# Cross-attention block followed by a top-2 mixture-of-experts feed-forward layer

A Trainium2 kernel in raw Bass, and a series of changes to it. Each change is traced through the code, then its result is given.

The kernel runs three phases: `attention` writes normalised rows to regions of `routed_in`, one region per expert, `experts` runs the feed-forward network, and `combine` gathers, weights and normalises the results. In `experts`, 72 slots of 128 rows are processed in order, and tables such as `owner`, `need` and `end_slot`, built by the vector engine, tell the engines which expert a slot uses and when an expert's slots are finished. Expert weights are split into high and low parts in a two-half ring: expert 0 by the scalar and vector engines, experts 1 to 7 by the Pool engine. SP loads `tile` and stores `y`, the tensor engine transposes and multiplies, the scalar engine applies Gelu, and the vector engine adds biases and forms low parts. Cross-engine order within a phase comes from counted semaphores such as `w1_ready`, `rT_ready`, `hT_ready` and `y_ready`.

## The inputs

The reference program's inputs, by name, type and shape:

~~~text
x: float32 [32, 128, 256]
ctx_768: float32 [32, 128, 192]
L0_xattn_Wq: float32 [256, 1024]
L0_xattn_Wk: float32 [192, 1024]
L0_xattn_Wv: float32 [192, 1024]
L0_xattn_Wo: float32 [1024, 256]
L0_xattn_bo: float32 [256]
L0_ffn_Wg: float32 [256, 8]
L0_ffn_bg: float32 [8]
L0_ffn_W1: float32 [8, 256, 1024]
L0_ffn_b1: float32 [8, 1024]
L0_ffn_W2: float32 [8, 1024, 256]
L0_ffn_b2: float32 [8, 256]
L0_ffn_gamma: float32 [256]
L0_ffn_beta: float32 [256]
~~~

## The kernel

This version passes the check below. Parts that the changes do not touch are left out, as marked.

~~~python
from contextlib import ExitStack
import concourse.bass as bass
from concourse import mybir
F32 = mybir.dt.float32
F32R = mybir.dt.float32r
BF16 = mybir.dt.bfloat16
I32 = mybir.dt.int32
U32 = mybir.dt.uint32
ALU = mybir.AluOpType
ACT = mybir.ActivationFunctionType
AX_X = mybir.AxisListType.X
P = 128
B, D, DC = 32, 256, 192
HEADS, DH = 16, 64
INNER = HEADS * DH
GB = 4
GT = GB * P
NG = B // GB
NM = INNER // P
KD = D // P
E, H = 8, 1024
KH = H // P
REGION = B * P + P
SLOTS = (2 * B * P + E * (P - 1)) // P + 1
RING = 2
WIDE = KD * H
TILE_BITS = 7
assert KD * H == KH * D and 1 << TILE_BITS == P
EPS = 1e-5
CELLS = 16
RSQRT_SEED = 0x5F3759DF
# ... lines 32 to 41 left out
ROUTING_STEPS = {0: ["z0", "z1"], 2: ["logits"], 4: ["rank"]}
FIRST, LATER, LAST = pair_bank_order(False), pair_bank_order(True), ["z0", "z1", "logits", "rank"]
# ... lines 44 to 52 left out
def is_first(g):
    return isinstance(g, int) and g == 0
def build(nc, x, ctx_in, Wq, Wk, Wv, Wo, bo, Wg, bg, W1, b1, W2, b2, gamma, beta, out):
    x2_dram = nc.dram_tensor("x2_dram", (B * P, D), F32).ap()
    z_dram = nc.dram_tensor("z_dram", (B * P, D), F32).ap()
    routed_in = nc.dram_tensor("routed_in", (E * REGION + P, D), F32).ap()
    routed_out = nc.dram_tensor("routed_out", (SLOTS * P, D), F32).ap()
    with ExitStack() as whole:
        def keep(name, shape, dt):
            return whole.enter_context(nc.sbuf_tensor(name, shape, dt))
# ... lines 63 to 71 left out
        combine(nc, x2_dram, z_dram, routed_out, gamma, beta, places_all, weights_all, cells, out)
def carry(eng, cell):
    return eng.tensor_tensor(cell[:, 0:1], cell[:, 1:2], cell[:, 1:2], ALU.add)
class Links:
    def __init__(self, eng, sem, before=0):
        self.eng, self.sem, self.before, self.n = eng, sem, before, 0
    def __call__(self, ins):
        self.n += 1
        ins.then_inc(self.sem, 1)
        self.eng.wait_ge(self.sem, self.before + self.n)
def rsqrt_and_shift(nc, link, mv, t, rstd, shift):
    v, a = t[:, 0:GB], t[:, GB:2 * GB]
# ... lines 84 to 95 left out
def attention(nc, x, ctx_in, Wq, Wk, Wv, Wo, bo, Wg, bg, x2_dram, z_dram, routed_in,
              ident, places_all, weights_all, chosen_sum, ones_b, cells):
    with ExitStack() as ctx:
        def sb(name, shape, dt=F32):
            return ctx.enter_context(nc.sbuf_tensor(name, shape, dt))
        def psum(name, shape):
            return ctx.enter_context(nc.psum_tensor(name, shape, F32))
        def sem(name):
            return ctx.enter_context(nc.semaphore(name))
# ... lines 105 to 163 left out
        block = ctx.enter_context(nc.Block())
        def take(eng, name, g):
            b, n = pair_bank(name, g)
            if not (isinstance(n, int) and n == 0):
                eng.wait_ge(free[b], n)
            return b
        def filled(eng, name, g):
            b, n = pair_bank(name, g)
            eng.wait_ge(full[b], n + 1)
            return b
        def drained(eng, name, g, taken=None):
            b, n = pair_bank(name, g)
            if b != taken:
                eng.wait_ge(free[b], n + 1)
        @block.sync
        def _(sp):
            def load_x(g):
                sp.dma_start(xin[:, :, :], x[bass.ds(g * GB, GB), :, :].rearrange("b p d -> p b d")).then_inc(x_in, 16)
            def load_c(g):
                src = ctx_in[bass.ds(g * GB, GB), :, :]
                sp.dma_start(cin[:, :, 0:DC], src.rearrange("b p d -> p b d")).then_inc(c_in, 16)
                sp.dma_start(cin[:, :, DC:2 * P], src[:, :, P:DC].rearrange("b p d -> p b d")).then_inc(c_in, 16)
            load_c(0)
            load_x(0)
            with sp.Fori(1, NG) as g:
                row = sp.snap(g * (GB * P) - GB * P)
                sp.wait_ge(cT_hi_ready, 2 * g)
                load_c(g)
                sp.wait_ge(x_used, g)
                load_x(g)
                sp.wait_ge(x2_ready, GB * g)
                sp.dma_start(x2_dram[bass.ds(row, GT), :].rearrange("(b p) d -> p b d", p=P), x2[:, :, :]).then_inc(x2_stored, 16)
                sp.wait_ge(z_ready, g)
                sp.dma_start(z_dram[bass.ds(row, GT), :].rearrange("(b p) d -> p b d", p=P), z[:, :, :]).then_inc(z_stored, 16)
            sp.wait_ge(x2_ready, GB * NG)
            last = (NG - 1) * GT
            sp.dma_start(x2_dram[last:last + GT, :].rearrange("(b p) d -> p b d", p=P), x2[:, :, :]).then_inc(x2_stored, 16)
            sp.wait_ge(z_ready, NG)
            sp.dma_start(z_dram[last:last + GT, :].rearrange("(b p) d -> p b d", p=P), z[:, :, :]).then_inc(z_stored, 16)
            sp.wait_ge(x2_stored, 16 * NG)
            sp.wait_ge(z_stored, 16 * NG)
        @block.gpsimd
        def _(pool):
            pool.memset(ident[:, :], 0.0).then_inc(const_step, 1)
            pool.memset(before[:, :], 1.0).then_inc(const_step, 1)
            pool.memset(cells[:, :, :], 0.0).then_inc(const_ready, 1)
            pool.memset(ones_b[:, :], 1.0).then_inc(const_ready, 1)
            pool.iota(expert_no[:, :], [[1, E]], base=0, channel_multiplier=0,
# ... lines 212 to 242 left out
            def scatter(g, picks):
                if picks[0][0] == 0:
                    pool.wait_ge(places_ready, g)
                    carry(pool, cells[:, 2, :])
                for b, k in picks:
                    pool.indirect_dma_start(
                        out=routed_in, out_offset=bass.IndirectOffsetOnAxis(ap=places[:, b, k:k + 1], axis=0),
                        in_=z[:, b, :], in_offset=None).then_inc(scattered, 16)
            def steps(g):
                for m in range(NM):
# ... lines 253 to 271 left out
        def _(act):
            def halves(n):
                return stage[:, n % 2, 0:INNER], stage[:, n % 2, INNER:2 * INNER]
            act.dma_start(stage[:, 0, 0:INNER], Wv[0:P, :]).then_inc(w_in[0], 16)
            act.dma_start(stage[0:DH, 0, INNER:], Wv[P:DC, :]).then_inc(w_in[0], 16)
            act.dma_start(stage[DH:P, 0, INNER:], Wv[P:DC, :]).then_inc(w_in[0], 16)
            act.dma_start(stage[:, 1, 0:INNER], Wk[0:P, :]).then_inc(w_in[1], 16)
            act.dma_start(stage[0:DH, 1, INNER:], Wk[P:DC, :]).then_inc(w_in[1], 16)
            act.dma_start(stage[DH:P, 1, INNER:], Wk[P:DC, :]).then_inc(w_in[1], 16)
            act.dma_start(bo_all[:, :], bo.rearrange("(a n) -> a n", a=1).to_broadcast([P, D])).then_inc(small_in, 16)
            act.dma_start(bg_all[:, :], bg.rearrange("(a n) -> a n", a=1).to_broadcast([P, E])).then_inc(small_in, 16)
            act.dma_start(wg[:, :, :], Wg.rearrange("(k p) e -> p k e", p=P)).then_inc(small_in, 16)
            for n, (hi, end) in enumerate(((wv_hi, wv_end), (wk_hi, wk_end))):
                act.wait_ge(w_in[n], 48)
                nc.scalar.activation(hi[:, :], halves(n)[0], ACT.Copy).then_inc(w_hi, 1)
                nc.scalar.activation(end[:, :], halves(n)[1], ACT.Copy).then_inc(w_hi, 1)
            act.wait_ge(w_ready, 1)
            act.dma_start(stage[:, 0, :].rearrange("p (k n) -> p k n", k=KD), Wq.rearrange("(k p) n -> p k n", p=P)).then_inc(w_in[2], 16)
            act.wait_ge(w_ready, 2)
            act.dma_start(stage[:, 1, :].rearrange("p (k n) -> p k n", k=NM), Wo.rearrange("(k p) n -> p k n", p=P)).then_inc(w_in[3], 16)
            act.wait_ge(w_in[2], 16)
            nc.scalar.activation(wq_hi[:, :, :].rearrange("p k n -> p (k n)"), stage[:, 0, :], ACT.Copy).then_inc(w_hi, 1)
            act.wait_ge(w_in[3], 16)
            nc.scalar.activation(wo_hi[:, :, :].rearrange("p k n -> p (k n)"), stage[:, 1, :], ACT.Copy).then_inc(w_hi, 1)
            def queries_keys(g, m):
                if not (is_first(g) and m < 2):
# ... lines 298 to 302 left out
            def group(g):
                gate = not is_first(g)
                for k, hi in enumerate((cT_hi, cT_end_hi)):
                    b = filled(act, f"c{k}", g)
                    nc.scalar.activation(hi[:, :], pair[:, b, :], ACT.Copy).then_inc(cT_hi_ready, 1)
                for j in range(2 * GB):
                    b = filled(act, f"v{j}", g)
# ... lines 310 to 330 left out
            def probs_out(g, m):
                for a in range(2):
                    act.wait_ge(t_full, g * (2 * NM) + 2 * m + a + 1)
                    nc.scalar.activation(probsT[:, m % 2, a, :, :], t_ps[:, a, :, :], ACT.Copy).then_inc(pT_ready, 1)
            def outputs_hi(g, m):
                b = filled(act, f"o{m}", g)
                if not is_first(g):
                    act.wait_ge(x2_ready, GB * g)
                nc.scalar.activation(oT_hi[:, m, :], pair[:, b, :], ACT.Copy).then_inc(oT_hi_ready, 1)
# ... lines 340 to 353 left out
        def _(dve):
            for n, (lo, hi, end) in enumerate(((wv_lo, wv_hi, wv_end), (wk_lo, wk_hi, wk_end))):
                dve.wait_ge(w_hi, 2 * n + 2)
                nc.vector.tensor_tensor(lo[:, :], stage[:, n, 0:INNER], hi[:, :].bitcast(F32), ALU.subtract)
                nc.vector.tensor_tensor(end[DH:P, :], stage[DH:P, n, INNER:], end[DH:P, :].bitcast(F32), ALU.subtract).then_inc(w_ready, 1)
            def late_weights():
                dve.wait_ge(w_hi, 5)
                nc.vector.tensor_tensor(wq_lo[:, :, :].rearrange("p k n -> p (k n)"), stage[:, 0, :],
                                        wq_hi[:, :, :].rearrange("p k n -> p (k n)").bitcast(F32), ALU.subtract).then_inc(w_ready, 1)
                dve.wait_ge(w_hi, 6)
                nc.vector.tensor_tensor(wo_lo[:, :, :].rearrange("p k n -> p (k n)"), stage[:, 1, :],
                                        wo_hi[:, :, :].rearrange("p k n -> p (k n)").bitcast(F32), ALU.subtract).then_inc(w_ready, 1)
            def statistics(link, src):
                for b in range(GB):
# ... lines 368 to 373 left out
            def norm1(g, link):
                dve.wait_ge(x_in, g * 16 + 16)
                if not is_first(g):
                    dve.wait_ge(x_used, g)
                statistics(link, xin)
                rsqrt_and_shift(nc, link, mv, tmp, rstd1[:, :], shift1[:, :]).then_inc(norm1_ready, 1)
            def norm2(g, link):
                dve.wait_ge(x2_ready, GB * g)
                if not (isinstance(g, int) and g == 1):
                    dve.wait_ge(z_ready, g - 1)
                statistics(link, x2)
                rsqrt_and_shift(nc, link, mv, tmp, rstd2[:, :], shift2[:, :]).then_inc(norm2_ready, 1)
            def outputs_lo(g, m):
                b = pair_bank(f"o{m}", g)[0]
                dve.wait_ge(oT_hi_ready, g * NM + m + 1)
                i = nc.vector.tensor_tensor(oT_lo[:, m, :], pair[:, b, :], oT_hi[:, m, :].bitcast(F32), ALU.subtract)
                i.then_inc(free[b], 1)
            def group(g, link):
# ... lines 392 to 410 left out
                for m in range(NM):
# ... lines 412 to 415 left out
                    for a in range(2):
                        link(nc.vector.tensor_reduce(row_max[:, a, :], s_ps[:, m % 2, a, :, :], AX_X, ALU.max))
                        nc.vector.tensor_tensor(probs[:, m % 2, a, :, :], s_ps[:, m % 2, a, :, :],
                                                row_max[:, a, :].unsqueeze(2).to_broadcast([P, GB, P]), ALU.subtract).then_inc(shifted, 1)
                        if a == 0 and m >= 2:
                            outputs_lo(g, m - 2)
# ... lines 422 to 437 left out
            def routing(g, m, link):
                if m == 2:
# ... lines 440 to 447 left out
                    link(i)
                    nc.vector.tensor_tensor(gap[:, :], best[:, :, 1], best[:, :, 0], ALU.subtract).then_inc(gap_ready, 1)
                    for t in range(GB):
                        i = nc.vector.max_index(best_at[:, t, :], best[:, t, :], logits[:, t, :])
# ... lines 452 to 492 left out
        def _(pe):
            mm, tr = nc.tensor.matmul, nc.tensor.transpose
            def three(out, a_hi, a_lo, b_hi, b_lo, start, stop):
                mm(out, a_hi, b_hi, start=start, stop=False)
                mm(out, a_hi, b_lo, start=False, stop=False)
                return mm(out, a_lo, b_hi, start=False, stop=stop)
# ... lines 499 to 543 left out
            def project_out(g, t, ms):
                rows = slice(t * P, t * P + P)
                if 0 in ms:
                    pe.wait_ge(shifted, g * (2 * NM) + (2 * NM - 2 if t < 2 else 2 * NM))
                for m in ms:
                    if (t, m) in ((0, NM - 4), (0, NM - 3), (2, NM - 2), (0, NM - 1)):
# ... lines 550 to 641 left out
LINKS_PER_GROUP = 75
def experts(nc, W1, b1, W2, b2, routed_in, routed_out, ident, places_all, chosen_sum, ones_b, cells):
    with ExitStack() as ctx:
        def sb(name, shape, dt=F32):
            return ctx.enter_context(nc.sbuf_tensor(name, shape, dt))
        def psum(name, shape):
            return ctx.enter_context(nc.psum_tensor(name, shape, F32))
        def sem(name):
            return ctx.enter_context(nc.semaphore(name))
# ... lines 651 to 653 left out
        w1_first, w2_first = sb("w1_first", [P, WIDE]), sb("w2_first", [P, WIDE])
        b1_all, b2_all = sb("b1_all", [P, RING * H]), sb("b2_all", [P, RING * D])
        zeros = sb("zeros", [P, D])
        counts, tiles, ends = sb("counts", [P, E]), sb("tiles", [P, E]), sb("ends", [P, E])
        tiles_i = sb("tiles_i", [P, E], I32)
        slot_no, regions = sb("slot_no", [P, SLOTS]), sb("regions", [P, E])
        passed, passed_tiles = sb("passed", [P, SLOTS, E]), sb("passed_tiles", [P, SLOTS, E])
        slot_expert, tile_no = sb("slot_expert", [P, SLOTS]), sb("tile_no", [P, SLOTS])
        move, move_step = sb("move", [P, E]), sb("move_step", [P, E])
        place_in, moved, beyond = sb("place_in", [P, 2 * B]), sb("moved", [P, 2 * B]), sb("beyond", [P, 2 * B, E])
        slot_row, half = sb("slot_row", [P, SLOTS]), sb("half", [P, SLOTS], I32)
        x_row = sb("x_row", [P, SLOTS], I32)
        owner = sb("owner", [P, SLOTS], I32)
        need = sb("need", [P, SLOTS], I32)
        w_at = sb("w_at", [P, SLOTS], I32)
        b1_at, b2_at = sb("b1_at", [P, SLOTS], I32), sb("b2_at", [P, SLOTS], I32)
        end_slot = sb("end_slot", [P, E], I32)
        pad_row = sb("pad_row", [P, E], I32)
        tile = sb("tile", [P, 2, D])
        rT_hi, rT_lo = sb("rT_hi", [P, KD, P], F32R), sb("rT_lo", [P, KD, P], F32R)
        hid = sb("hid", [P, H])
        hT_hi, hT_lo = sb("hT_hi", [P, KH, P], F32R), sb("hT_lo", [P, KH, P], F32R)
        y = sb("y", [P, 2, D])
        h_ps, ht_ps = psum("h_ps", [P, 2, 512]), psum("ht_ps", [P, 2, 4, P])
        rt_ps, yo_ps, n_ps = psum("rt_ps", [P, 4, P]), psum("yo_ps", [P, 512]), psum("n_ps", [P, 512])
        no_ready, counted, chain = sem("no_ready"), sem("counted"), sem("table_chain")
        pads_ready, slots_ready = sem("pads_ready"), sem("slots_ready")
        padded, zeros_ready = sem("padded"), sem("zeros_ready")
        first_in, first_hi = [sem("first1_in"), sem("first2_in")], sem("first_hi")
        w1_in, w2_in, b_in, w_hi_done = sem("w1_in"), sem("w2_in"), sem("b_in"), sem("w_hi_done")
        w1_ready, w2_ready = sem("w1_ready"), sem("w2_ready")
        tile_in = [sem("tile0_in"), sem("tile1_in")]
        rt_full, rT_hi_ready, rT_ready = sem("rt_full"), sem("rT_hi_ready"), sem("rT_ready")
        h_full, h_biased, h_ready = sem("h_full"), sem("h_biased"), sem("h_ready")
        ht_full, hT_hi_ready, hT_ready = sem("ht_full"), sem("hT_hi_ready"), sem("hT_ready")
        yo_full, y_ready = sem("yo_full"), sem("y_ready")
        y_stored = [sem("y0_stored"), sem("y1_stored")]
        block = ctx.enter_context(nc.Block())
        def from_table(eng, table, s, top, least=0):
            return eng.value_load(table[0:1, bass.ds(s, 1)], min_val=least, max_val=top)
        @block.sync
        def _(sp):
            sp.dma_start(w1_first[:, :].rearrange("p (k h) -> p k h", k=KD), W1[0].rearrange("(k p) h -> p k h", p=P)).then_inc(first_in[0], 16)
            sp.dma_start(w2_first[:, :].rearrange("p (k d) -> p k d", k=KH), W2[0].rearrange("(k p) d -> p k d", p=P)).then_inc(first_in[1], 16)
            sp.wait_ge(zeros_ready, 1)
            sp.dma_start(routed_in[E * REGION:E * REGION + P, :], zeros[:, :]).then_inc(padded, 16)
            sp.wait_ge(pads_ready, 1)
            with sp.Fori(0, E) as e:
                row = from_table(sp, pad_row, e, E * REGION - P)
                sp.dma_start(routed_in[bass.ds(row, P), :], zeros[:, :]).then_inc(padded, 16)
            sp.wait_ge(slots_ready, 1)
            sp.wait_ge(padded, 16 * (E + 1))
            for s in range(2):
                row = from_table(sp, x_row, s, E * REGION)
                sp.dma_start(tile[:, s, :], routed_in[bass.ds(row, P), :]).then_inc(tile_in[s], 16)
            def load(s, j):
                row = from_table(sp, x_row, sp.snap(s + 2), E * REGION)
                sp.wait_ge(rt_full, s + 1)
                sp.dma_start(tile[:, j, :], routed_in[bass.ds(row, P), :]).then_inc(tile_in[j], 16)
            def store(s, j):
                row = s * P if isinstance(s, int) else sp.snap(s * P)
                sp.wait_ge(y_ready, s + 2)
                sp.dma_start(routed_out[bass.ds(row, P), :], y[:, j, :]).then_inc(y_stored[j], 16)
            load(0, 0)
            load(1, 1)
            with sp.Fori(0, SLOTS // 2 - 2) as i:
                for j in range(2):
                    s = sp.snap(i * 2 + j)
                    load(sp.snap(s + 2), j)
                    store(s, j)
            for s in range(SLOTS - 4, SLOTS):
                store(s, s % 2)
            sp.wait_ge(y_stored[0], 16 * (SLOTS // 2))
            sp.wait_ge(y_stored[1], 16 * (SLOTS // 2))
        @block.gpsimd
        def _(pool):
            def load_weights(e):
                one = bass.ds(e, 1)
                pool.dma_start(w1_stage[:, :].rearrange("p (k h) -> p k h", k=KD), W1[one, :, :].rearrange("a (k p) h -> p (a k) h", p=P)).then_inc(w1_in, 16)
                pool.dma_start(w2_stage[:, :].rearrange("p (k d) -> p k d", k=KH), W2[one, :, :].rearrange("a (k p) d -> p (a k) d", p=P)).then_inc(w2_in, 16)
            def load_biases(e, r):
                one = bass.ds(e, 1)
                pool.dma_start(b1_all[:, r * H:r * H + H], b1[one, :].to_broadcast([P, H])).then_inc(b_in, 16)
                pool.dma_start(b2_all[:, r * D:r * D + D], b2[one, :].to_broadcast([P, D])).then_inc(b_in, 16)
            load_weights(1)
            pool.memset(zeros[:, :], 0.0).then_inc(zeros_ready, 1)
            pool.iota(slot_no[:, :], [[1, SLOTS]], base=0, channel_multiplier=0,
                      allow_small_or_imprecise_dtypes=True).then_inc(no_ready, 1)
            pool.iota(regions[:, :], [[REGION, E]], base=0, channel_multiplier=0,
                      allow_small_or_imprecise_dtypes=True).then_inc(no_ready, 1)
            load_biases(0, 0)
            pool.wait_ge(b_in, 32)
            load_biases(1, 1)
            def split(e, r):
                at = slice(r * WIDE, r * WIDE + WIDE)
                for n, (hi, lo, stage, came, ready) in enumerate(((w1_hi, w1_lo, w1_stage, w1_in, w1_ready),
                                                                  (w2_hi, w2_lo, w2_stage, w2_in, w2_ready))):
                    pool.wait_ge(came, 16 * e)
                    carry(pool, cells[:, 5 + n, :])
                    pool.tensor_scalar(hi[:, at], stage[:, :], 1.0, 0.0, ALU.mult, ALU.add).then_inc(w_hi_done, 1)
                    pool.wait_ge(b_in, 32 * e + 32)
                    if isinstance(e, int) and e == 1:
                        pool.wait_ge(ready, 1)
                    pool.wait_ge(w_hi_done, 2 * e - 1 + n)
                    pool.tensor_tensor(lo[:, at], stage[:, :], hi[:, at].bitcast(F32), ALU.subtract).then_inc(ready, 1)
            def weights(e, r, more):
                done = from_table(pool, end_slot, pool.snap(e - RING) if not isinstance(e, int) else e - RING, SLOTS + 1, 1)
                pool.wait_ge(y_ready, done)
                carry(pool, cells[:, 7, :])
                load_biases(e, r)
                split(e, r)
                if more:
                    after(e)
            def after(e):
                pool.wait_ge(w1_ready, e + 1)
                pool.wait_ge(w2_ready, e + 1)
                load_weights(e + 1 if isinstance(e, int) else pool.snap(e + 1))
            split(1, 1)
            after(1)
            pool.wait_ge(slots_ready, 1)
            with pool.Fori(1, E // 2 - 1) as i:
                weights(pool.snap(i * 2), 0, True)
                weights(pool.snap(i * 2 + 1), 1, True)
            weights(E - 2, 0, True)
            weights(E - 1, 1, False)
        @block.scalar
        def _(act):
            for n, (hi, stage) in enumerate(((w1_hi, w1_first), (w2_hi, w2_first))):
                act.wait_ge(first_in[n], 16)
                nc.scalar.activation(hi[:, 0:WIDE], stage[:, :], ACT.Identity).then_inc(first_hi, 1)
            def high_inputs(s):
                act.wait_ge(rt_full, s + 1)
                nc.scalar.activation(rT_hi[:, :, :], rt_ps[:, 0:KD, :], ACT.Identity).then_inc(rT_hi_ready, 1)
            def high_hidden(s):
                for a in range(2):
                    act.wait_ge(ht_full, 2 * s + a + 1)
                    nc.scalar.activation(hT_hi[:, 4 * a:4 * a + 4, :], ht_ps[:, a, :, :], ACT.Identity).then_inc(hT_hi_ready, 1)
            def gelu(s):
                for a in range(2):
                    act.wait_ge(h_biased, 2 * s + a + 1)
                    nc.scalar.activation(hid[:, 512 * a:512 * a + 512], hid[:, 512 * a:512 * a + 512], ACT.Gelu).then_inc(h_ready, 1)
            high_inputs(0)
            gelu(0)
            high_inputs(1)
            high_hidden(0)
            with act.Fori(1, SLOTS - 1) as s:
                gelu(s)
                high_inputs(act.snap(s + 1))
                high_hidden(s)
            gelu(SLOTS - 1)
            high_hidden(SLOTS - 1)
        @block.vector
        def _(dve):
            link = Links(dve, chain)
            dve.wait_ge(counted, 1)
            link(nc.vector.tensor_copy(counts[:, :], n_ps[:, 0:E]))
            dve.wait_ge(no_ready, 2)
            nc.vector.tensor_tensor(pad_row[:, :], counts[:, :], regions[:, :], ALU.add).then_inc(pads_ready, 1)
            link(nc.vector.tensor_scalar(tiles_i[:, :], counts[:, :], float(P - 1), None, ALU.add))
            link(nc.vector.tensor_scalar(tiles_i[:, :], tiles_i[:, :], TILE_BITS, None, ALU.logical_shift_right))
            link(nc.vector.tensor_copy(tiles[:, :], tiles_i[:, :]))
            link(nc.vector.tensor_copy(ends[:, 0:1], tiles[:, 0:1]))
            for e in range(1, E):
                link(nc.vector.tensor_tensor(ends[:, e:e + 1], ends[:, e - 1:e], tiles[:, e:e + 1], ALU.add))
            nc.vector.tensor_scalar(end_slot[:, :], ends[:, :], 1.0, None, ALU.add).then_inc(y_ready, 1)
            link(nc.vector.tensor_tensor(passed[:, :, :], slot_no[:, :].unsqueeze(2).to_broadcast([P, SLOTS, E]),
                                         ends[:, :].unsqueeze(1).to_broadcast([P, SLOTS, E]), ALU.is_ge))
            nc.vector.tensor_reduce(slot_expert[:, :], passed[:, :, :], AX_X, ALU.add)
            link(nc.vector.tensor_tensor(passed_tiles[:, :, :], passed[:, :, :],
                                         tiles[:, :].unsqueeze(1).to_broadcast([P, SLOTS, E]), ALU.mult))
            link(nc.vector.tensor_reduce(tile_no[:, :], passed_tiles[:, :, :], AX_X, ALU.add))
            link(nc.vector.tensor_tensor(tile_no[:, :], slot_no[:, :], tile_no[:, :], ALU.subtract))
            link(nc.vector.tensor_scalar(tile_no[:, :], tile_no[:, :], float(P), None, ALU.mult))
            link(nc.vector.scalar_tensor_tensor(out=slot_row[:, :], in0=slot_expert[:, :], scalar=float(REGION),
                                                in1=tile_no[:, :], op0=ALU.mult, op1=ALU.add))
            nc.vector.tensor_scalar(x_row[:, :], slot_row[:, :], float(E * REGION), None, ALU.min)
            link(nc.vector.tensor_scalar(owner[:, :], slot_expert[:, :], float(E - 1), None, ALU.min))
            nc.vector.tensor_scalar(need[:, :], owner[:, :], 1.0, None, ALU.add)
            link(nc.vector.tensor_scalar(half[:, :], owner[:, :], RING - 1, None, ALU.bitwise_and))
            nc.vector.tensor_scalar(w_at[:, :], half[:, :], float(WIDE), None, ALU.mult)
            nc.vector.tensor_scalar(b1_at[:, :], half[:, :], float(H), None, ALU.mult)
            nc.vector.tensor_scalar(b2_at[:, :], half[:, :], float(D), None, ALU.mult).then_inc(slots_ready, 1)
            for n, (lo, hi, stage) in enumerate(((w1_lo, w1_hi, w1_first), (w2_lo, w2_hi, w2_first))):
                dve.wait_ge(first_hi, n + 1)
                nc.vector.tensor_tensor(lo[:, 0:WIDE], stage[:, :], hi[:, 0:WIDE].bitcast(F32), ALU.subtract).then_inc((w1_ready, w2_ready)[n], 1)
            dve.wait_ge(b_in, 64)
            dve.wait_ge(slots_ready, 1)
            def low_inputs(s):
                dve.wait_ge(rT_hi_ready, s + 1)
                nc.vector.tensor_tensor(rT_lo[:, :, :], rt_ps[:, 0:KD, :], rT_hi[:, :, :].bitcast(F32), ALU.subtract).then_inc(rT_ready, 1)
            def low_hidden(s):
                for a in range(2):
                    dve.wait_ge(hT_hi_ready, 2 * s + a + 1)
                    nc.vector.tensor_tensor(hT_lo[:, 4 * a:4 * a + 4, :], ht_ps[:, a, :, :],
                                            hT_hi[:, 4 * a:4 * a + 4, :].bitcast(F32), ALU.subtract).then_inc(hT_ready, 1)
            def bias_hidden(s):
                at = from_table(dve, b1_at, s, (RING - 1) * H)
                ats = [dve.snap(at + 512 * a) for a in range(2)]
                for a in range(2):
                    dve.wait_ge(h_full, 2 * s + a + 1)
                    nc.vector.tensor_tensor(hid[:, 512 * a:512 * a + 512], h_ps[:, a, :], b1_all[:, bass.ds(ats[a], 512)], ALU.add).then_inc(h_biased, 1)
            def outputs(s, j):
                at = from_table(dve, b2_at, s, (RING - 1) * D)
                if not (isinstance(s, int) and s < 2):
                    dve.wait_ge(y_stored[j], (s // 2) * 16 if isinstance(s, int) else s * 8 - 8 * j)
                dve.wait_ge(yo_full, s + 1)
                nc.vector.tensor_tensor(y[:, j, :], yo_ps[:, 0:D], b2_all[:, bass.ds(at, D)], ALU.add).then_inc(y_ready, 1)
            def step(s, j, more=True):
                bias_hidden(s)
                if more:
                    low_inputs(s + 1 if isinstance(s, int) else dve.snap(s + 1))
                if not (isinstance(s, int) and s == 0):
                    outputs(s - 1 if isinstance(s, int) else dve.snap(s - 1), 1 - j)
                low_hidden(s)
# ... lines 868 to 892 left out
        def _(pe):
            mm, tr = nc.tensor.matmul, nc.tensor.transpose
            mm(n_ps[:, 0:E], ones_b[:, :], chosen_sum[:, :], start=True, stop=True).then_inc(counted, 1)
            def three(out, a_hi, a_lo, b_hi, b_lo, start, stop):
                mm(out, a_hi, b_hi, start=start, stop=False)
                mm(out, a_hi, b_lo, start=False, stop=False)
                return mm(out, a_lo, b_hi, start=False, stop=stop)
            def transpose_inputs(s, j):
                pe.wait_ge(tile_in[j], (s // 2 + 1) * 16 if isinstance(s, int) else s * 8 + (16 - 8 * j))
                for k in range(KD):
                    i = tr(rt_ps[:, k, :], tile[:, j, k * P:k * P + P], ident[:, :])
                i.then_inc(rt_full, 1)
            def hidden(s):
                at = from_table(pe, w_at, s, (RING - 1) * WIDE)
                needed = from_table(pe, need, s, E, 1)
                ats = [pe.snap(at + 512 * n) for n in range(4)]
                pe.wait_ge(w1_ready, needed)
                pe.wait_ge(rT_ready, s + 1)
                for a in range(2):
                    if not (isinstance(s, int) and s == 0):
                        pe.wait_ge(h_biased, 2 * s + a - 1)
                    for k in range(KD):
                        cols = bass.ds(ats[2 * k + a], 512)
                        i = three(h_ps[:, a, :], rT_hi[:, k, :], rT_lo[:, k, :], w1_hi[:, cols], w1_lo[:, cols], k == 0, k == KD - 1)
                    i.then_inc(h_full, 1)
            def transpose_hidden(s):
                for a in range(2):
                    pe.wait_ge(h_ready, 2 * s + a + 1)
                    for k in range(4):
                        i = tr(ht_ps[:, a, k, :], hid[:, (4 * a + k) * P:(4 * a + k) * P + P], ident[:, :])
                    i.then_inc(ht_full, 1)
            def outputs(s):
                at = from_table(pe, w_at, s, (RING - 1) * WIDE)
                needed = from_table(pe, need, s, E, 1)
                ats = [pe.snap(at + D * k) for k in range(KH)]
                pe.wait_ge(w2_ready, needed)
                if not (isinstance(s, int) and s == 0):
                    pe.wait_ge(y_ready, s + 1)
                for k in range(KH):
                    if k % 4 == 0:
                        pe.wait_ge(hT_ready, 2 * s + 1 + k // 4)
                    cols = bass.ds(ats[k], D)
                    i = three(yo_ps[:, 0:D], hT_hi[:, k, :], hT_lo[:, k, :], w2_hi[:, cols], w2_lo[:, cols], k == 0, k == KH - 1)
                i.then_inc(yo_full, 1)
            def step(s, j):
                hidden(s)
                if not (isinstance(s, int) and s == SLOTS - 1):
                    transpose_inputs(s + 1 if isinstance(s, int) else pe.snap(s + 1), 1 - j)
                if not (isinstance(s, int) and s == 0):
                    outputs(s - 1 if isinstance(s, int) else pe.snap(s - 1))
                transpose_hidden(s)
            transpose_inputs(0, 0)
            pe.wait_ge(slots_ready, 1)
            step(0, 0)
            with pe.Fori(0, SLOTS // 2 - 1) as i:
                step(pe.snap(i * 2 + 1), 1)
                step(pe.snap(i * 2 + 2), 0)
            step(SLOTS - 1, 1)
            outputs(SLOTS - 1)
def combine(nc, x2_dram, z_dram, routed_out, gamma, beta, places_all, weights_all, cells, out):
    with ExitStack() as ctx:
        def sb(name, shape, dt=F32):
            return ctx.enter_context(nc.sbuf_tensor(name, shape, dt))
        def sem(name):
            return ctx.enter_context(nc.semaphore(name))
# ... lines 958 to 974 left out
        def _(sp):
            sp.dma_start(gamma_all[:, :], gamma.rearrange("(a n) -> a n", a=1).to_broadcast([P, D])).then_inc(params_in, 16)
            sp.dma_start(beta_all[:, :], beta.rearrange("(a n) -> a n", a=1).to_broadcast([P, D])).then_inc(params_in, 16)
            def load(g, j):
                row = g * GT if isinstance(g, int) else sp.snap(g * GT)
                if not isinstance(g, int):
                    sp.wait_ge(result_ready, g - 1)
                sp.dma_start(z[:, j, :, :], z_dram[bass.ds(row, GT), :].rearrange("(b p) d -> p b d", p=P)).then_inc(z_in[j], 16)
                sp.dma_start(x2[:, j, :, :], x2_dram[bass.ds(row, GT), :].rearrange("(b p) d -> p b d", p=P)).then_inc(x2_in[j], 16)
            def store(g, j):
                at = g * GB if isinstance(g, int) else sp.snap(g * GB)
                sp.wait_ge(result_ready, g + 1)
                sp.dma_start(out[bass.ds(at, GB), :, :].rearrange("b p d -> p b d"), result[:, j, :, :]).then_inc(out_stored[j], 16)
            load(0, 0)
            load(1, 1)
            with sp.Fori(1, NG // 2) as i:
                for j in range(2):
                    g = sp.snap(i * 2 + j)
                    before = sp.snap(g - 2)
                    load(g, j)
                    store(before, j)
            store(NG - 2, 0)
            store(NG - 1, 1)
            sp.wait_ge(out_stored[0], 16 * (NG // 2))
            sp.wait_ge(out_stored[1], 16 * (NG // 2))
        @block.gpsimd
        def _(pool):
            def gather(g, j):
                pool.wait_ge(rows_ready, g + 1)
                if not isinstance(g, int):
                    pool.wait_ge(summed, g - 1)
                    carry(pool, cells[:, 8 + j, :])
                for b in range(GB):
                    for k in range(2):
                        pool.indirect_dma_start(
                            out=y[:, j, b, k, :], out_offset=None, in_=routed_out,
                            in_offset=bass.IndirectOffsetOnAxis(ap=rows[:, j, b, k:k + 1], axis=0)).then_inc(y_in[j], 16)
            def add_beta(g, j):
                pool.wait_ge(params_in, 32)
                pool.wait_ge(x2_in[j], (g // 2 + 1) * 16 if isinstance(g, int) else g * 8 + (16 - 8 * j))
                pool.tensor_tensor(x2[:, j, :, :], x2[:, j, :, :], beta_all[:, :].unsqueeze(1).to_broadcast([P, GB, D]), ALU.add).then_inc(x2_beta_ready, 1)
            gather(0, 0)
            gather(1, 1)
            with pool.Fori(1, NG // 2) as i:
                gather(pool.snap(i * 2), 0)
                add_beta(pool.snap(i * 2 - 2), 0)
                gather(pool.snap(i * 2 + 1), 1)
                add_beta(pool.snap(i * 2 - 1), 1)
            add_beta(NG - 2, 0)
            add_beta(NG - 1, 1)
        @block.scalar
        def _(act):
            def group(g, j):
                act.wait_ge(norm_ready, g + 1)
                if not (isinstance(g, int) and g < 2):
                    act.wait_ge(result_ready, g - 1)
                for b in range(GB):
                    i = nc.scalar.activation(normed[:, j, b, :], r[:, j, b, :], ACT.Identity, scale=rstd[:, j, b:b + 1], bias=shift[:, j, b:b + 1])
                i.then_inc(normed_ready, 1)
            group(0, 0)
            group(1, 1)
            with act.Fori(1, NG // 2) as i:
                group(act.snap(i * 2), 0)
                group(act.snap(i * 2 + 1), 1)
        @block.vector
        def _(dve):
            def take_rows(g, j):
                at = g if isinstance(g, int) else dve.snap(g)
                nc.vector.tensor_copy(rows[:, j, :, :], places_all[:, bass.ds(at, 1), :, :].rearrange("p g t k -> p (g t) k")).then_inc(rows_ready, 1)
            def add_up(g, j, link):
                fixed = isinstance(g, int)
                if not (fixed and g < 2):
                    dve.wait_ge(normed_ready, g - 1)
                dve.wait_ge(z_in[j], (g // 2 + 1) * 16 if fixed else g * 8 + (16 - 8 * j))
                dve.wait_ge(y_in[j], (g // 2 + 1) * (32 * GB) if fixed else g * (16 * GB) + (32 - 16 * j) * GB)
                for k in range(2):
                    for b in range(GB):
                        w = weights_all[:, bass.ds(g, 1), b:b + 1, k:k + 1].rearrange("p g t k -> p (g t k)")
                        i = nc.vector.scalar_tensor_tensor(out=r[:, j, b, :], in0=y[:, j, b, k, :], scalar=w,
                                                           in1=(z if k == 0 else r)[:, j, b, :], op0=ALU.mult, op1=ALU.add)
                    link(i)
                for b in range(GB):
                    i = nc.vector.bn_stats(stats[:, b, :], r[:, j, b, :])
                i.then_inc(summed, 1)
                dve.wait_ge(summed, g + 1)
                carry(nc.vector, cells[:, 10, :])
                for b in range(GB):
                    i = nc.vector.bn_aggr(mv[:, b, :], stats[:, b, :])
                link(i)
            def scale(g, j, link):
                rsqrt_and_shift(nc, link, mv, tmp, rstd[:, j, :], shift[:, j, :]).then_inc(norm_ready, 1)
            def finish(g, j, link):
                if not (isinstance(g, int) and g < 2):
                    dve.wait_ge(out_stored[j], g * 8 - 8 * j)
                dve.wait_ge(x2_beta_ready, g + 1)
                dve.wait_ge(normed_ready, g + 1)
                link(nc.vector.tensor_tensor(normed[:, j, :, :], normed[:, j, :, :], gamma_all[:, :].unsqueeze(1).to_broadcast([P, GB, D]), ALU.mult))
                nc.vector.tensor_tensor(result[:, j, :, :], normed[:, j, :, :], x2[:, j, :, :], ALU.add).then_inc(result_ready, 1)
            def step(g, j, link, ahead=True):
                add_up(g, j, link)
                if ahead:
                    take_rows(g + 2, j)
                if not (isinstance(g, int) and g == 0):
                    finish(g - 1 if isinstance(g, int) else dve.snap(g - 1), 1 - j, link)
                scale(g, j, link)
            take_rows(0, 0)
            take_rows(1, 1)
            dve.wait_ge(params_in, 32)
            link = Links(dve, chain)
            step(0, 0, link)
            step(1, 1, link)
            step(2, 0, link)
            with dve.Fori(1, NG // 2 - 2) as i:
                link = Links(dve, chain, i * (2 * STEP_LINKS) + (STEP_LINKS - 1))
                step(dve.snap(i * 2 + 1), 1, link)
                step(dve.snap(i * 2 + 2), 0, link)
                assert link.n == 2 * STEP_LINKS
            link = Links(dve, chain, (NG - 3) * STEP_LINKS - 1)
            step(NG - 3, 1, link)
            step(NG - 2, 0, link, False)
            step(NG - 1, 1, link, False)
            finish(NG - 1, 1, link)
STEP_LINKS = 16
_INS = ["x", "ctx_768", "L0_xattn_Wq", "L0_xattn_Wk", "L0_xattn_Wv", "L0_xattn_Wo", "L0_xattn_bo", "L0_ffn_Wg",
        "L0_ffn_bg", "L0_ffn_W1", "L0_ffn_b1", "L0_ffn_W2", "L0_ffn_b2", "L0_ffn_gamma", "L0_ffn_beta"]
def kernel(**inputs):
# ... lines 1101 to 1105 left out
    for name in _INS:
        a = _np.ascontiguousarray(inputs[name])
        arrays[f"in_{name}"] = a
        args.append(nc.dram_tensor(f"in_{name}", a.shape, mybir.dt.from_np(a.dtype), kind="ExternalInput").ap())
    args.append(nc.dram_tensor("out_0", (B, P, D), F32, kind="ExternalOutput").ap())
# ... lines 1111 to 1114 left out
~~~

## The check

Each version is built for the chip and then run in the instruction-level simulator with its race detector on. The run must end, and the outputs must be finite and agree with the reference within bounds. A version can fail by a data race (a PSUM bank conflict among them), a semaphore race, a deadlock, NaN or inf, wrong values, a read of memory that it has not written, or a refusal by the build. The simulator fills memory that was never written with NaN and refuses most reads of bytes that still belong to an earlier tile.

## Change 1, to the kernel above

~~~diff
--- before.py
+++ after.py
@@ -904,9 +904,9 @@
                 i.then_inc(rt_full, 1)
             def hidden(s):
                 at = from_table(pe, w_at, s, (RING - 1) * WIDE)
-                needed = from_table(pe, need, s, E, 1)
+                expert = from_table(pe, owner, s, E - 1)
                 ats = [pe.snap(at + 512 * n) for n in range(4)]
-                pe.wait_ge(w1_ready, needed)
+                pe.wait_ge(w1_ready, expert)
                 pe.wait_ge(rT_ready, s + 1)
                 for a in range(2):
                     if not (isinstance(s, int) and s == 0):
@@ -923,11 +923,11 @@
                     i.then_inc(ht_full, 1)
             def outputs(s):
                 at = from_table(pe, w_at, s, (RING - 1) * WIDE)
-                needed = from_table(pe, need, s, E, 1)
+                expert = from_table(pe, owner, s, E - 1)
                 ats = [pe.snap(at + D * k) for k in range(KH)]
-                pe.wait_ge(w2_ready, needed)
+                pe.wait_ge(w2_ready, expert)
                 if not (isinstance(s, int) and s == 0):
-                    pe.wait_ge(y_ready, s + 1)
+                    pe.wait_ge(y_ready, s)
                 for k in range(KH):
                     if k % 4 == 0:
                         pe.wait_ge(hT_ready, 2 * s + 1 + k // 4)
~~~

The change makes `hidden` and `outputs` on the tensor engine read `owner` instead of `need` for their `w1_ready` and `w2_ready` waits, and lowers the `y_ready` wait in `outputs` to `s`. Two things are to be checked: whether a count of `owner` covers the split of the slot's own expert, and whether a `y_ready` of `s` covers the reading of `yo_ps` for slot `s - 1`.

The vector engine makes the first increment of `w1_ready`, after expert 0's subtraction. Pool then adds one per `split`, and `pool.wait_ge(ready, 1)` holds its first until the vector engine's is in. Expert `e` is therefore split at count `e + 1`, while `pe.wait_ge(w1_ready, expert)` asks for `e`. For expert 1 the vector engine alone meets the wait. `w_at` is then 2048, and the matmul reads the half of `w1_hi` that `pool.tensor_scalar(hi[:, at], ...)` in `split(1, 1)` may still be writing. The waits on `rT_ready` and `h_biased` come from the vector engine, whose printed waits on Pool's work (`no_ready` at 2, `b_in` at 64) concern instructions ahead of `split(1, 1)`. This is a data race on `w1_hi`.

`y_ready` holds one increment from `end_slot` plus one per slot, so `s` does not count slot `s - 1`. The `hT_ready` wait at `2 * s + 1` does cover it: `low_hidden(s)` follows the vector engine's `outputs(s - 1, ...)`, and the Trainium skill's TensorE page calls that queue strict FIFO. `w2_ready` is equally short, a second fault, but `outputs(s)` is issued one step after `hidden(s)`.

Verdict: it fails with a data race.

Result: the version failed with a data race.

~~~text
RaceCondition: Single-core race (core 0)
READ(w1_hi) without proper synchronization with prior op WRITE(w1_hi) which is Pool instruction #311, but this READ is only synchronized with Pool instructions through #305.
Prior Instruction I-3189 :  PL TensorScalarPtr out=[dt.float32r@w1_hi_set+2048:[[4096, 128], [1, 2048]]] in=[dt.float32@w1_stage_set:[[2048, 128], [1, 2048]], 1, 0] op0=AluOpType.mult reverse0=False op1=AluOpType.add reverse1=False apply_transpose=False is_tensor_scalar_addr=False is_scalar_tensor_tensor=False is_tensor_tensor_scan=False negate_second_output=False  update:S[w_hi_done]++1
[cut]
~~~

## Change 2, to the kernel above

This one passes the check and is taken as given; some later changes start from it.

~~~diff
--- before.py
+++ after.py
@@ -679,7 +679,7 @@
         no_ready, counted, chain = sem("no_ready"), sem("counted"), sem("table_chain")
         pads_ready, slots_ready = sem("pads_ready"), sem("slots_ready")
         padded, zeros_ready = sem("padded"), sem("zeros_ready")
-        first_in, first_hi = [sem("first1_in"), sem("first2_in")], sem("first_hi")
+        first_in, first_hi, first_ready = [sem("first1_in"), sem("first2_in")], sem("first_hi"), sem("first_ready")
         w1_in, w2_in, b_in, w_hi_done = sem("w1_in"), sem("w2_in"), sem("b_in"), sem("w_hi_done")
         w1_ready, w2_ready = sem("w1_ready"), sem("w2_ready")
         tile_in = [sem("tile0_in"), sem("tile1_in")]
~~~

## Change 3, to the kernel above

~~~diff
--- before.py
+++ after.py
@@ -712,7 +712,7 @@
                 sp.dma_start(tile[:, j, :], routed_in[bass.ds(row, P), :]).then_inc(tile_in[j], 16)
             def store(s, j):
                 row = s * P if isinstance(s, int) else sp.snap(s * P)
-                sp.wait_ge(y_ready, s + 2)
+                sp.wait_ge(y_ready, s + 1)
                 sp.dma_start(routed_out[bass.ds(row, P), :], y[:, j, :]).then_inc(y_stored[j], 16)
             load(0, 0)
             load(1, 1)
@@ -749,24 +749,20 @@
                 for n, (hi, lo, stage, came, ready) in enumerate(((w1_hi, w1_lo, w1_stage, w1_in, w1_ready),
                                                                   (w2_hi, w2_lo, w2_stage, w2_in, w2_ready))):
                     pool.wait_ge(came, 16 * e)
-                    carry(pool, cells[:, 5 + n, :])
                     pool.tensor_scalar(hi[:, at], stage[:, :], 1.0, 0.0, ALU.mult, ALU.add).then_inc(w_hi_done, 1)
                     pool.wait_ge(b_in, 32 * e + 32)
-                    if isinstance(e, int) and e == 1:
-                        pool.wait_ge(ready, 1)
                     pool.wait_ge(w_hi_done, 2 * e - 1 + n)
                     pool.tensor_tensor(lo[:, at], stage[:, :], hi[:, at].bitcast(F32), ALU.subtract).then_inc(ready, 1)
             def weights(e, r, more):
-                done = from_table(pool, end_slot, pool.snap(e - RING) if not isinstance(e, int) else e - RING, SLOTS + 1, 1)
+                done = from_table(pool, end_slot, pool.snap(e - RING) if not isinstance(e, int) else e - RING, SLOTS)
                 pool.wait_ge(y_ready, done)
-                carry(pool, cells[:, 7, :])
                 load_biases(e, r)
                 split(e, r)
                 if more:
                     after(e)
             def after(e):
-                pool.wait_ge(w1_ready, e + 1)
-                pool.wait_ge(w2_ready, e + 1)
+                pool.wait_ge(w1_ready, e)
+                pool.wait_ge(w2_ready, e)
                 load_weights(e + 1 if isinstance(e, int) else pool.snap(e + 1))
             split(1, 1)
             after(1)
~~~

The change lowers the `y_ready` wait in `store` and the waits in `after` by one, shifts the `end_slot` bounds down by one, and removes from `split` and `weights` the `carry` calls and the first `ready` wait. Two things are to be checked: whether `y_ready` at `s + 1` means `y` holds slot `s`, and whether `after` lets `load_weights` overwrite `w1_stage` and `w2_stage` only once `split` has read them.

`y_ready` still receives one increment from the `end_slot` instruction and one per slot, so `s + 1` counts slots 0 to `s - 1`, and `store(s, j)` may read `y` before slot `s` is there. `after(1)` asks `w1_ready` and `w2_ready` for 1, which the vector engine's expert 0 increments satisfy, so `load_weights(2)` may overwrite `w2_stage` while `split(1, 1)` reads it. Both waits are too low.

A third place is met before either. `w1_ready` is incremented by the vector engine for expert 0 and by Pool in `split(1, 1)`. With `pool.wait_ge(ready, 1)` gone, Pool's waits there (`w1_in` at 16, `b_in` at 64, `w_hi_done` at 1) all concern its own DMAs and instructions, so nothing puts its increment second. For a slot of expert 0 `needed` is 1, and `pe.wait_ge(w1_ready, needed)` can pass on either increment: a semaphore race.

`hidden(0)` precedes the transposes of slot 2, whose `rt_full` of 3 lets SP reach `store(0, 0)`. Pool's `w1_ready` increment stands ahead of `after(1)` in its program.

Verdict: it fails with a semaphore race.

Result: the version failed with a semaphore race.

~~~text
SemaphoreRace: PE (I-3840) waits for semaphore $154 w1_ready >= 1, which can be met by DVE (I-3475) (incremented it to 1) and also by Pool (I-3191) (incremented it to 2): on hardware the wait may pass after either.
~~~

## Change 4, on top of change 2

~~~diff
--- before.py
+++ after.py
@@ -664,7 +664,6 @@
         slot_row, half = sb("slot_row", [P, SLOTS]), sb("half", [P, SLOTS], I32)
         x_row = sb("x_row", [P, SLOTS], I32)
         owner = sb("owner", [P, SLOTS], I32)
-        need = sb("need", [P, SLOTS], I32)
         w_at = sb("w_at", [P, SLOTS], I32)
         b1_at, b2_at = sb("b1_at", [P, SLOTS], I32), sb("b2_at", [P, SLOTS], I32)
         end_slot = sb("end_slot", [P, E], I32)
@@ -689,8 +688,8 @@
         yo_full, y_ready = sem("yo_full"), sem("y_ready")
         y_stored = [sem("y0_stored"), sem("y1_stored")]
         block = ctx.enter_context(nc.Block())
-        def from_table(eng, table, s, top, least=0):
-            return eng.value_load(table[0:1, bass.ds(s, 1)], min_val=least, max_val=top)
+        def from_table(eng, table, s, top):
+            return eng.value_load(table[0:1, bass.ds(s, 1)], min_val=0, max_val=top)
         @block.sync
         def _(sp):
             sp.dma_start(w1_first[:, :].rearrange("p (k h) -> p k h", k=KD), W1[0].rearrange("(k p) h -> p k h", p=P)).then_inc(first_in[0], 16)
@@ -712,7 +711,7 @@
                 sp.dma_start(tile[:, j, :], routed_in[bass.ds(row, P), :]).then_inc(tile_in[j], 16)
             def store(s, j):
                 row = s * P if isinstance(s, int) else sp.snap(s * P)
-                sp.wait_ge(y_ready, s + 2)
+                sp.wait_ge(y_ready, s + 1)
                 sp.dma_start(routed_out[bass.ds(row, P), :], y[:, j, :]).then_inc(y_stored[j], 16)
             load(0, 0)
             load(1, 1)
@@ -752,12 +751,10 @@
                     carry(pool, cells[:, 5 + n, :])
                     pool.tensor_scalar(hi[:, at], stage[:, :], 1.0, 0.0, ALU.mult, ALU.add).then_inc(w_hi_done, 1)
                     pool.wait_ge(b_in, 32 * e + 32)
-                    if isinstance(e, int) and e == 1:
-                        pool.wait_ge(ready, 1)
                     pool.wait_ge(w_hi_done, 2 * e - 1 + n)
                     pool.tensor_tensor(lo[:, at], stage[:, :], hi[:, at].bitcast(F32), ALU.subtract).then_inc(ready, 1)
             def weights(e, r, more):
-                done = from_table(pool, end_slot, pool.snap(e - RING) if not isinstance(e, int) else e - RING, SLOTS + 1, 1)
+                done = from_table(pool, end_slot, pool.snap(e - RING) if not isinstance(e, int) else e - RING, SLOTS)
                 pool.wait_ge(y_ready, done)
                 carry(pool, cells[:, 7, :])
                 load_biases(e, r)
@@ -765,8 +762,8 @@
                 if more:
                     after(e)
             def after(e):
-                pool.wait_ge(w1_ready, e + 1)
-                pool.wait_ge(w2_ready, e + 1)
+                pool.wait_ge(w1_ready, e)
+                pool.wait_ge(w2_ready, e)
                 load_weights(e + 1 if isinstance(e, int) else pool.snap(e + 1))
             split(1, 1)
             after(1)
@@ -815,7 +812,7 @@
             link(nc.vector.tensor_copy(ends[:, 0:1], tiles[:, 0:1]))
             for e in range(1, E):
                 link(nc.vector.tensor_tensor(ends[:, e:e + 1], ends[:, e - 1:e], tiles[:, e:e + 1], ALU.add))
-            nc.vector.tensor_scalar(end_slot[:, :], ends[:, :], 1.0, None, ALU.add).then_inc(y_ready, 1)
+            nc.vector.tensor_copy(end_slot[:, :], ends[:, :])
             link(nc.vector.tensor_tensor(passed[:, :, :], slot_no[:, :].unsqueeze(2).to_broadcast([P, SLOTS, E]),
                                          ends[:, :].unsqueeze(1).to_broadcast([P, SLOTS, E]), ALU.is_ge))
             nc.vector.tensor_reduce(slot_expert[:, :], passed[:, :, :], AX_X, ALU.add)
@@ -828,14 +825,13 @@
                                                 in1=tile_no[:, :], op0=ALU.mult, op1=ALU.add))
             nc.vector.tensor_scalar(x_row[:, :], slot_row[:, :], float(E * REGION), None, ALU.min)
             link(nc.vector.tensor_scalar(owner[:, :], slot_expert[:, :], float(E - 1), None, ALU.min))
-            nc.vector.tensor_scalar(need[:, :], owner[:, :], 1.0, None, ALU.add)
             link(nc.vector.tensor_scalar(half[:, :], owner[:, :], RING - 1, None, ALU.bitwise_and))
             nc.vector.tensor_scalar(w_at[:, :], half[:, :], float(WIDE), None, ALU.mult)
             nc.vector.tensor_scalar(b1_at[:, :], half[:, :], float(H), None, ALU.mult)
             nc.vector.tensor_scalar(b2_at[:, :], half[:, :], float(D), None, ALU.mult).then_inc(slots_ready, 1)
             for n, (lo, hi, stage) in enumerate(((w1_lo, w1_hi, w1_first), (w2_lo, w2_hi, w2_first))):
                 dve.wait_ge(first_hi, n + 1)
-                nc.vector.tensor_tensor(lo[:, 0:WIDE], stage[:, :], hi[:, 0:WIDE].bitcast(F32), ALU.subtract).then_inc((w1_ready, w2_ready)[n], 1)
+                nc.vector.tensor_tensor(lo[:, 0:WIDE], stage[:, :], hi[:, 0:WIDE].bitcast(F32), ALU.subtract).then_inc(first_ready, 1)
             dve.wait_ge(b_in, 64)
             dve.wait_ge(slots_ready, 1)
             def low_inputs(s):
@@ -904,9 +900,9 @@
                 i.then_inc(rt_full, 1)
             def hidden(s):
                 at = from_table(pe, w_at, s, (RING - 1) * WIDE)
-                needed = from_table(pe, need, s, E, 1)
+                expert = from_table(pe, owner, s, E - 1)
                 ats = [pe.snap(at + 512 * n) for n in range(4)]
-                pe.wait_ge(w1_ready, needed)
+                pe.wait_ge(w1_ready, expert)
                 pe.wait_ge(rT_ready, s + 1)
                 for a in range(2):
                     if not (isinstance(s, int) and s == 0):
@@ -923,11 +919,11 @@
                     i.then_inc(ht_full, 1)
             def outputs(s):
                 at = from_table(pe, w_at, s, (RING - 1) * WIDE)
-                needed = from_table(pe, need, s, E, 1)
+                expert = from_table(pe, owner, s, E - 1)
                 ats = [pe.snap(at + D * k) for k in range(KH)]
-                pe.wait_ge(w2_ready, needed)
+                pe.wait_ge(w2_ready, expert)
                 if not (isinstance(s, int) and s == 0):
-                    pe.wait_ge(y_ready, s + 1)
+                    pe.wait_ge(y_ready, s)
                 for k in range(KH):
                     if k % 4 == 0:
                         pe.wait_ge(hT_ready, 2 * s + 1 + k // 4)
@@ -943,6 +939,7 @@
                 transpose_hidden(s)
             transpose_inputs(0, 0)
             pe.wait_ge(slots_ready, 1)
+            pe.wait_ge(first_ready, 2)
             step(0, 0)
             with pe.Fori(0, SLOTS // 2 - 1) as i:
                 step(pe.snap(i * 2 + 1), 1)
@@ -1003,7 +1000,7 @@
                 pool.wait_ge(rows_ready, g + 1)
                 if not isinstance(g, int):
                     pool.wait_ge(summed, g - 1)
-                    carry(pool, cells[:, 8 + j, :])
+                carry(pool, cells[:, 8 + j, :])
                 for b in range(GB):
                     for k in range(2):
                         pool.indirect_dma_start(
~~~

The change counts expert 0's split on `first_ready`, drops `need` and the `end_slot` increment of `y_ready`, lowers the dependent waits by one, and runs `carry` in every `gather`. Two things are to be checked: whether every wait on `w1_ready`, `w2_ready` and `y_ready` matches its remaining increments, and whether the `carry` in the first two gathers touches `cells` safely.

`w1_ready` and `w2_ready` are now incremented only by Pool, once per `split`, so count `e` means experts 1 to `e`. The tensor engine asks for `owner`, `after(e)` for `e`, and expert 0 has `pe.wait_ge(first_ready, 2)`. `y_ready` counts one per slot, matching `s + 1` in `store`, `s` in `outputs` and `end_slot` equal to `ends`. The counts match.

`carry(pool, cells[:, 8 + j, :])` writes cell 8 in `gather(0, 0)` and again for group 2. Between them Pool waits for `rows_ready` at 3 and `summed` at 1. `summed` follows `y_in[0]` at 128, eight gather DMAs times 16, which report data landed, not the first `carry`. The Trainium skill's GPSIMD page says consecutive Pool instructions are no barrier between cores and a pair of cores generates descriptors. Pool's only compute instruction here with a `then_inc` is in `add_beta`, issued after group 2's gather. No semaphore separates the two writes of cell 8: a data race.

A chip would not be harmed: each core's queue is FIFO, and both writes store the same sum.

Verdict: it fails with a data race.

Result: the version failed with a data race.

~~~text
RaceCondition: Single-core race (core 0)
WRITE(cells) without proper synchronization with prior op WRITE(cells) which is Pool instruction #382, but this WRITE is only synchronized with Pool instructions through #381.
Prior Instruction I-4716 :  PL TensorTensor wait:S[rows_ready]>=1 out=[dt.float32@cells_set+16:[[32, 128], [1, 1]]] in=[dt.float32@cells_set+17:[[32, 128], [1, 1]], dt.float32@cells_set+17:[[32, 128], [1, 1]]] op=AluOpType.add 
Current Instruction I-4780 :  PL TensorTensor wait:S[summed]>=R[Pool_tmp_4777] out=[dt.float32@cells_set+16:[[32, 128], [1, 1]]] in=[dt.float32@cells_set+17:[[32, 128], [1, 1]], dt.float32@cells_set+17:[[32, 128], [1, 1]]] op=AluOpType.add 
~~~

## Change 5, on top of change 2

~~~diff
--- before.py
+++ after.py
@@ -664,7 +664,6 @@
         slot_row, half = sb("slot_row", [P, SLOTS]), sb("half", [P, SLOTS], I32)
         x_row = sb("x_row", [P, SLOTS], I32)
         owner = sb("owner", [P, SLOTS], I32)
-        need = sb("need", [P, SLOTS], I32)
         w_at = sb("w_at", [P, SLOTS], I32)
         b1_at, b2_at = sb("b1_at", [P, SLOTS], I32), sb("b2_at", [P, SLOTS], I32)
         end_slot = sb("end_slot", [P, E], I32)
@@ -689,8 +688,8 @@
         yo_full, y_ready = sem("yo_full"), sem("y_ready")
         y_stored = [sem("y0_stored"), sem("y1_stored")]
         block = ctx.enter_context(nc.Block())
-        def from_table(eng, table, s, top, least=0):
-            return eng.value_load(table[0:1, bass.ds(s, 1)], min_val=least, max_val=top)
+        def from_table(eng, table, s, top):
+            return eng.value_load(table[0:1, bass.ds(s, 1)], min_val=0, max_val=top)
         @block.sync
         def _(sp):
             sp.dma_start(w1_first[:, :].rearrange("p (k h) -> p k h", k=KD), W1[0].rearrange("(k p) h -> p k h", p=P)).then_inc(first_in[0], 16)
@@ -712,7 +711,7 @@
                 sp.dma_start(tile[:, j, :], routed_in[bass.ds(row, P), :]).then_inc(tile_in[j], 16)
             def store(s, j):
                 row = s * P if isinstance(s, int) else sp.snap(s * P)
-                sp.wait_ge(y_ready, s + 2)
+                sp.wait_ge(y_ready, s + 1)
                 sp.dma_start(routed_out[bass.ds(row, P), :], y[:, j, :]).then_inc(y_stored[j], 16)
             load(0, 0)
             load(1, 1)
@@ -752,12 +751,10 @@
                     carry(pool, cells[:, 5 + n, :])
                     pool.tensor_scalar(hi[:, at], stage[:, :], 1.0, 0.0, ALU.mult, ALU.add).then_inc(w_hi_done, 1)
                     pool.wait_ge(b_in, 32 * e + 32)
-                    if isinstance(e, int) and e == 1:
-                        pool.wait_ge(ready, 1)
                     pool.wait_ge(w_hi_done, 2 * e - 1 + n)
                     pool.tensor_tensor(lo[:, at], stage[:, :], hi[:, at].bitcast(F32), ALU.subtract).then_inc(ready, 1)
             def weights(e, r, more):
-                done = from_table(pool, end_slot, pool.snap(e - RING) if not isinstance(e, int) else e - RING, SLOTS + 1, 1)
+                done = from_table(pool, end_slot, pool.snap(e - RING) if not isinstance(e, int) else e - RING, SLOTS)
                 pool.wait_ge(y_ready, done)
                 carry(pool, cells[:, 7, :])
                 load_biases(e, r)
@@ -765,8 +762,8 @@
                 if more:
                     after(e)
             def after(e):
-                pool.wait_ge(w1_ready, e + 1)
-                pool.wait_ge(w2_ready, e + 1)
+                pool.wait_ge(w1_ready, e)
+                pool.wait_ge(w2_ready, e)
                 load_weights(e + 1 if isinstance(e, int) else pool.snap(e + 1))
             split(1, 1)
             after(1)
@@ -815,7 +812,7 @@
             link(nc.vector.tensor_copy(ends[:, 0:1], tiles[:, 0:1]))
             for e in range(1, E):
                 link(nc.vector.tensor_tensor(ends[:, e:e + 1], ends[:, e - 1:e], tiles[:, e:e + 1], ALU.add))
-            nc.vector.tensor_scalar(end_slot[:, :], ends[:, :], 1.0, None, ALU.add).then_inc(y_ready, 1)
+            nc.vector.tensor_copy(end_slot[:, :], ends[:, :])
             link(nc.vector.tensor_tensor(passed[:, :, :], slot_no[:, :].unsqueeze(2).to_broadcast([P, SLOTS, E]),
                                          ends[:, :].unsqueeze(1).to_broadcast([P, SLOTS, E]), ALU.is_ge))
             nc.vector.tensor_reduce(slot_expert[:, :], passed[:, :, :], AX_X, ALU.add)
@@ -828,14 +825,13 @@
                                                 in1=tile_no[:, :], op0=ALU.mult, op1=ALU.add))
             nc.vector.tensor_scalar(x_row[:, :], slot_row[:, :], float(E * REGION), None, ALU.min)
             link(nc.vector.tensor_scalar(owner[:, :], slot_expert[:, :], float(E - 1), None, ALU.min))
-            nc.vector.tensor_scalar(need[:, :], owner[:, :], 1.0, None, ALU.add)
             link(nc.vector.tensor_scalar(half[:, :], owner[:, :], RING - 1, None, ALU.bitwise_and))
             nc.vector.tensor_scalar(w_at[:, :], half[:, :], float(WIDE), None, ALU.mult)
             nc.vector.tensor_scalar(b1_at[:, :], half[:, :], float(H), None, ALU.mult)
             nc.vector.tensor_scalar(b2_at[:, :], half[:, :], float(D), None, ALU.mult).then_inc(slots_ready, 1)
             for n, (lo, hi, stage) in enumerate(((w1_lo, w1_hi, w1_first), (w2_lo, w2_hi, w2_first))):
                 dve.wait_ge(first_hi, n + 1)
-                nc.vector.tensor_tensor(lo[:, 0:WIDE], stage[:, :], hi[:, 0:WIDE].bitcast(F32), ALU.subtract).then_inc((w1_ready, w2_ready)[n], 1)
+                nc.vector.tensor_tensor(lo[:, 0:WIDE], stage[:, :], hi[:, 0:WIDE].bitcast(F32), ALU.subtract).then_inc(first_ready, 1)
             dve.wait_ge(b_in, 64)
             dve.wait_ge(slots_ready, 1)
             def low_inputs(s):
@@ -904,9 +900,9 @@
                 i.then_inc(rt_full, 1)
             def hidden(s):
                 at = from_table(pe, w_at, s, (RING - 1) * WIDE)
-                needed = from_table(pe, need, s, E, 1)
+                expert = from_table(pe, owner, s, E - 1)
                 ats = [pe.snap(at + 512 * n) for n in range(4)]
-                pe.wait_ge(w1_ready, needed)
+                pe.wait_ge(w1_ready, expert)
                 pe.wait_ge(rT_ready, s + 1)
                 for a in range(2):
                     if not (isinstance(s, int) and s == 0):
@@ -923,11 +919,11 @@
                     i.then_inc(ht_full, 1)
             def outputs(s):
                 at = from_table(pe, w_at, s, (RING - 1) * WIDE)
-                needed = from_table(pe, need, s, E, 1)
+                expert = from_table(pe, owner, s, E - 1)
                 ats = [pe.snap(at + D * k) for k in range(KH)]
-                pe.wait_ge(w2_ready, needed)
+                pe.wait_ge(w2_ready, expert)
                 if not (isinstance(s, int) and s == 0):
-                    pe.wait_ge(y_ready, s + 1)
+                    pe.wait_ge(y_ready, s)
                 for k in range(KH):
                     if k % 4 == 0:
                         pe.wait_ge(hT_ready, 2 * s + 1 + k // 4)
@@ -943,6 +939,7 @@
                 transpose_hidden(s)
             transpose_inputs(0, 0)
             pe.wait_ge(slots_ready, 1)
+            pe.wait_ge(first_ready, 2)
             step(0, 0)
             with pe.Fori(0, SLOTS // 2 - 1) as i:
                 step(pe.snap(i * 2 + 1), 1)
~~~

The change counts expert 0's split on `first_ready`, drops `need` and the `end_slot` increment of `y_ready`, and lowers the waits on `w1_ready`, `w2_ready` and `y_ready` by one. Two things are to be checked: whether each lowered wait still covers the data it guards, and whether `weights` overwrites the first ring half only after expert 0's split and uses are finished.

`y_ready` is now incremented only by the vector engine's `outputs`, once per slot. `store` at `s + 1` therefore has slot `s` in `y`, the tensor engine's `outputs(s)` at `s` has slot `s - 1` read out of `yo_ps`, and `weights` for expert `e` has every slot of experts 0 to `e - 2` finished. `ends` is at most 71, within the bound of 72. `w1_ready` and `w2_ready` count only Pool's `split` calls: `owner` = `e` means experts 1 to `e` are split, and `after(e)` at `e` means `split` has read both stages.

Expert 0 asks those two semaphores for 0, and `pe.wait_ge(first_ready, 2)` before `step(0, 0)` covers it. Both increments come from the vector engine's subtractions, each after its `first_hi` wait on the scalar engine. The second place rests on the inputs routing at least one row to expert 0, which makes `ends[0]` at least 1; no printed line forces this. `weights` for expert 2 then waits for all of expert 0's outputs. Their matmuls are issued after the `first_ready` wait, so the split and every use of that half precede Pool's writes.

Verdict: it passes the check.

Result: the version passed the check.

## Change 6, on top of change 5

~~~diff
--- before.py
+++ after.py
@@ -812,7 +812,7 @@
             link(nc.vector.tensor_copy(ends[:, 0:1], tiles[:, 0:1]))
             for e in range(1, E):
                 link(nc.vector.tensor_tensor(ends[:, e:e + 1], ends[:, e - 1:e], tiles[:, e:e + 1], ALU.add))
-            nc.vector.tensor_copy(end_slot[:, :], ends[:, :])
+            nc.vector.tensor_scalar(end_slot[:, :], ends[:, :], 1.0, None, ALU.add).then_inc(y_ready, 1)
             link(nc.vector.tensor_tensor(passed[:, :, :], slot_no[:, :].unsqueeze(2).to_broadcast([P, SLOTS, E]),
                                          ends[:, :].unsqueeze(1).to_broadcast([P, SLOTS, E]), ALU.is_ge))
             nc.vector.tensor_reduce(slot_expert[:, :], passed[:, :, :], AX_X, ALU.add)
~~~

The change again writes `end_slot` as `ends` plus one and lets that instruction increment `y_ready`. Two things are to be checked: whether the `y_ready` waits in `store` and in the tensor engine's `outputs` count that extra increment, and whether `end_slot` stays within the `SLOTS` bound and names the right `y_ready` value in `weights`.

`y_ready` gains 1 from the `end_slot` instruction before any slot, then 1 per call of the vector engine's `outputs`. `store(0, 0)` asks for `s + 1`, which is 1, and the first increment meets it. SP gets there once `rt_full` has reached 3, raised by the transposes of slot 2 in the tensor engine's step 1, ahead of its `outputs(0)`. The DMA may thus read `y[:, 0, :]` before slot 0 is written. The vector engine's `outputs(0, 0)` skips its `y_stored[j]` wait because `s < 2`, so its write to `y[:, 0, :]` is unordered against that read: a data race.

The tensor engine's `outputs(s)` at `s` is also one short. Its `hT_ready` wait at `2 * s + 1` covers `yo_ps`, since `low_hidden(s)` runs on the vector engine's strict FIFO queue behind `outputs(s - 1, ...)`.

`ends` is at most 71, from (8192 + 8 * 127) // 128, so `end_slot` is at most 72, the value of `SLOTS`. In `weights`, `ends` plus one with the extra increment means exactly `ends` finished slots. That place holds.

Verdict: it fails with a data race.

Result: the version failed with a data race.

~~~text
RaceCondition: Single-core race (core 0)
WRITE(y) without proper synchronization with prior op READ(y) that updates y0_stored to 16, but this WRITE only waited on y0_stored >= 0. The prior op is SDMA packets on HWDGE queue of SP (qSPDynamicHW) engines 0,1,2,3,4,5,6,7,8,9,10,11,12,13,14,15 (#56 on engine 0).
Prior Instruction I-3131 :  SP DMACopy out=[dt.float32@routed_out_set:R[SP_tmp_3129][[256, 128], [1, 256]], R64[SP_bcreg1_lo:SP_bcreg1_hi]] in=[dt.float32@y_set:[[512, 128], [1, 256]], R64[SP_bcreg1_lo:SP_bcreg1_hi]] queue=qSPDynamicHW mode=Copy oob_is_err=True cce_op=AluOpType.bypass single_packet=False ant_dge_precooked=True  update:S[y0_stored]+=16
[cut]
~~~

## Change 7, to the kernel above

~~~diff
--- before.py
+++ after.py
@@ -752,8 +752,6 @@
                     carry(pool, cells[:, 5 + n, :])
                     pool.tensor_scalar(hi[:, at], stage[:, :], 1.0, 0.0, ALU.mult, ALU.add).then_inc(w_hi_done, 1)
                     pool.wait_ge(b_in, 32 * e + 32)
-                    if isinstance(e, int) and e == 1:
-                        pool.wait_ge(ready, 1)
                     pool.wait_ge(w_hi_done, 2 * e - 1 + n)
                     pool.tensor_tensor(lo[:, at], stage[:, :], hi[:, at].bitcast(F32), ALU.subtract).then_inc(ready, 1)
             def weights(e, r, more):
~~~

The change removes from `split` the wait by which the Pool engine, for expert 1, held its subtraction until `ready` had reached 1. Two things are to be checked: whether a count of 1 on `w1_ready` or `w2_ready` always means that expert 0's low half is written, and whether `after(1)` still waits for both engines' increments before `load_weights`.

`w1_ready` has two sources. The vector engine adds 1 after writing expert 0's `w1_lo`, and Pool adds 1 at the end of the `w1` pass of each `split`. In `split(1, 1)` Pool still waits for `w1_in` at 16, `b_in` at 64 and `w_hi_done` at 1, all raised by its own DMAs and its own `tensor_scalar`. The vector engine waits for `first_hi`, raised by the scalar engine. No line now orders the two increments. For a slot of expert 0 `needed` is 1, so `pe.wait_ge(w1_ready, needed)` in `hidden` can pass on either, also while expert 0's low half is pending: a semaphore race.

`after(1)` asks both semaphores for 2, which takes the vector engine's one and Pool's one, so `load_weights(2)` still follows both.

On a chip the data would not be harmed. `pe.wait_ge(rT_ready, s + 1)` comes next, `low_inputs` is issued after both expert 0 subtractions, and the Trainium skill's TensorE page gives VectorE a strict FIFO queue. What breaks is the check's rule that a count must not be one that either of two unordered increments can meet.

Verdict: it fails with a semaphore race.

Result: the version failed with a semaphore race.

~~~text
SemaphoreRace: PE (I-3854) waits for semaphore $154 w1_ready >= 1, which can be met by DVE (I-3489) (incremented it to 1) and also by Pool (I-3192) (incremented it to 2): on hardware the wait may pass after either.
~~~
